# A change to a kernel

A Trainium2 kernel in raw Bass. Each change is traced through the code before it is run; then its result is given, and at the end why.

## The inputs

From the reference program:

~~~python
kernel_name = 'mk_xattn_ffn_d4_seqx_r8_a664a6'
~~~

The reference program's inputs, by name, type and shape:

~~~text
x: float32 [8, 128, 128]
ctx_1024: float32 [8, 128, 128]
mask_Bx1xSxS2_bk0: bool [8, 1, 128, 128]
L0_xattn_Wq: float32 [128, 128]
L0_xattn_Wk: float32 [128, 128]
L0_xattn_Wv: float32 [128, 128]
L0_xattn_Wo: float32 [128, 128]
L0_ffn_Ws: float32 [128, 8]
L0_ffn_bs: float32 [8]
L0_ffn_W1: float32 [8, 128, 512]
L0_ffn_b1: float32 [8, 512]
L0_ffn_W2: float32 [8, 512, 128]
L0_ffn_b2: float32 [8, 128]
L1_xattn_W_q: float32 [128, 128]
L1_xattn_W_k: float32 [128, 128]
L1_xattn_W_v: float32 [128, 128]
L1_xattn_W_proj: float32 [128, 128]
L1_xattn_b_proj: float32 [128]
L1_ffn_w_gate: float32 [384, 128]
L1_ffn_w_up: float32 [384, 128]
L1_ffn_w_down: float32 [128, 384]
L2_xattn_Wq: float32 [128, 128]
L2_xattn_bq: float32 [128]
L2_xattn_Wkv: float32 [128, 256]
L2_xattn_bkv: float32 [256]
L2_xattn_Wo: float32 [128, 128]
L2_xattn_bo: float32 [128]
L2_ffn_centroids: float32 [8, 128]
L2_ffn_ln_g: float32 [8, 128]
L2_ffn_ln_b: float32 [8, 128]
L2_ffn_W1: float32 [8, 128, 512]
L2_ffn_b1: float32 [8, 512]
L2_ffn_W2: float32 [8, 512, 128]
L2_ffn_b2: float32 [8, 128]
L3_xattn_Wq: float32 [16, 128, 8]
L3_xattn_bq: float32 [16, 8]
L3_xattn_Wk: float32 [16, 128, 8]
L3_xattn_bk: float32 [16, 8]
L3_xattn_Wv: float32 [16, 128, 8]
L3_xattn_bv: float32 [16, 8]
L3_xattn_Wo: float32 [128, 128]
L3_xattn_bo: float32 [128]
L3_ffn_routers: float32 [4, 128, 16]
L3_ffn_W1: float32 [16, 128, 512]
L3_ffn_W2: float32 [16, 512, 128]
~~~

## The kernel

This version passes the check below. Parts that the changes do not touch are left out, as marked.

~~~python
import concourse.bass as bass
from concourse import mybir
from contextlib import ExitStack
F32 = mybir.dt.float32
BF16 = mybir.dt.bfloat16
I32 = mybir.dt.int32
U32 = mybir.dt.uint32
U8 = mybir.dt.uint8
ALU = mybir.AluOpType
ACT = mybir.ActivationFunctionType
AX = mybir.AxisListType
P = 128
B = 8
# ... lines 14 to 16 left out
HC = 8
HV = 4
# ... lines 19 to 23 left out
QC = QF // P
# ... lines 25 to 33 left out
ORDER = [g for n in range(GS) for g in (n, GS + 2 * n, GS + 2 * n + 1)]
ORDER8 = ORDER[0:3 * (E8 * SB // P)] + list(range(GS + 2 * (E8 * SB // P), NG))
CAP = 128
RW = P + 4
PAD_ID = B * P
OLD = [B, NG, NG, NG]
# ... lines 40 to 45 stand in the diff
MAGIC = 1.5 * 2.0 ** 23
QMAX = 32767.0
WMAX = 7.0
# ... lines 49 to 64 left out
        self.before, self.par = before, par
# ... lines 66 to 74 left out
def build(nc, a, out):
    ctx = ExitStack()
    with ctx:
        def sb(name, shape, dt=F32):
            return ctx.enter_context(nc.sbuf_tensor(name, shape, dt))
        sems = {}
        def S(name):
            if name not in sems:
                sems[name] = ctx.enter_context(nc.semaphore(name))
            return sems[name]
# ... lines 85 to 97 left out
        scr = sb("scr", [P, 3 * QC * B * P])
        PT = [scr[:, 0:2048].rearrange("p (c n) -> p c n", c=2), scr[:, 6144:8192].rearrange("p (c n) -> p c n", c=2)]
        QT = scr[:, 2048:4096].rearrange("p (c b q) -> p c b q", c=2, b=B)
        Km = scr[:, 4096:6144].rearrange("p (u c v k) -> p u c v k", u=KB, c=2, v=2)
# ... lines 102 to 107 stand in the diff
        prest = scr[:, 8896:8896 + B * E8].rearrange("p (e b) -> p e b", e=E8)
        ties = scr[:, 8960:8960 + 3 * B * E8].rearrange("p (n b e) -> p n b e", n=3, b=B)
        brow = scr[0:2 * 8, 4096:4096 + P].rearrange("p (h r) -> p h r", h=HC)
# ... lines 111 to 119 stand in the diff
        wv = sb("wv", [P, 4, D])
        wo = sb("wo", [P, 4, D])
        bcol = sb("bcol", [P, 8, 2])
# ... lines 123 to 125 left out
        identb = sb("identb", [P, P], BF16)
# ... lines 127 to 129 left out
        hmask = sb("hmask", [P, HC])
        hmask4 = sb("hmask4", [P, HV])
        hmask2 = sb("hmask2", [P, 2])
        ind = sb("ind", [P, 2, 2, HC * P], BF16)
# ... lines 134 to 136 left out
        mv = sb("mv", [P, B, 2])
        rstd = sb("rstd", [P, B])
# ... lines 139 to 146 left out
        nbd = scr[:, 8320:8320 + GD * (FC + 1) * NS].rearrange("p (q c u) -> p q c u", q=GD, c=FC + 1)
# ... lines 148 to 165 left out
        iot = scr[:, 8448:8448 + P].bitcast(I32)
# ... lines 167 to 174 left out
        jcmp = scr[0:1, 7040:7040 + NB * E16].rearrange("p (j e) -> p j e", j=NB)
# ... lines 176 to 186 left out
        hb = sb("hb", [P, F])
        oU = hb
        hs = sb("hs", [P, F])
# ... lines 190 to 195 stand in the diff
        enough = sb("enough", [P, 1], BF16)
        idx = sb("idx", [P, E8], I32)
        idxf = sb("idxf", [P, E8])
        rv = sb("rv", [P, E8])
        xn2 = scr[:, 2048:3072].rearrange("p (b d) -> p b d", b=B)
        toki = scr[:, 0:B * P].bitcast(I32)
        tokf = scr[:, 1024:1024 + B * P]
        oh = scr[:, 2048:4096].rearrange("p (a t) -> p a t", a=2)
        ohT = scr[0:E8, 1024:1024 + B * P]
# ... lines 205 to 208 left out
        W1d = [KTf[:, 0:2 * F], KTf[:, 2 * F:4 * F], scr[:, 7296:7296 + 2 * F],
               b2r[:, :, :].rearrange("p e d -> p (e d)")]
        W2d = [b1r[:, 2 * n:2 * n + 2, :].rearrange("p u f -> p (u f)") for n in range(4)]
        xsg = scr[:, 0:1024].rearrange("p (a d) -> p a d", a=XG)
        ysg = scr[:, 1024:1024 + NG * D].rearrange("p (a d) -> p a d", a=NG)
        yt = scr[:, 3072:4096].rearrange("p (b d) -> p b d", b=B)
        lane1 = scr[:, 4096:4608].bitcast(BF16).rearrange("p (b s) -> p b s", b=B)
        hsg = scr[:, 4608:5632].rearrange("p (a f) -> p a f", a=2)
        hTg = scr[:, 5632:6656].rearrange("p (a f) -> p a f", a=2)
        group1 = scr[:, 6656:6656 + B * NG // 2].bitcast(BF16).rearrange("p (b g) -> p b g", b=B)
        tokg = scr[:, 6720:6720 + B * NG].bitcast(BF16).rearrange("p (b n g) -> p b n g", b=B, n=2)
        rows = scr[:, 0:NG * RW].rearrange("p (g c) -> p g c", g=NG)
        lanen = scr[:, 1600:2368].bitcast(BF16).rearrange("p (b s) -> p b s", b=NG)
        groupn = scr[:, 2368:2440].bitcast(BF16).rearrange("p (b g) -> p b g", b=NG)
        fromg = scr[:, 2440:2584].bitcast(BF16).rearrange("p (b n g) -> p b n g", b=NG, n=2)
        wg = scr[:, 2584:2800].bitcast(BF16).rearrange("p (b g n) -> p b g n", b=NG, n=3)
# ... lines 225 to 246 left out
        QG, QU, QV = (scr[:, QC * B * P * n:QC * B * P * (n + 1)].rearrange("p (c t) -> p c t", c=QC) for n in range(3))
# ... lines 248 to 250 left out
        psum = ctx.enter_context(nc.psum_tensor("psum", [P, 8, 512], F32))
        bank = [psum[:, n, :] for n in range(8)]
# ... lines 253 to 259 left out
        WU = 4
        def pair(u):
            return psum[:, u:u + 2, :].rearrange("p a n -> p (a n)")
        PAD = [("wq", 0, 0), ("wk", 0, 1), ("wq", 2, 2), ("wk", 2, 3), ("wq", 3, 4), ("wk", 3, 5)]
# ... lines 264 to 273 stand in the diff
            for i in tiles:
                for c in range(2):
                    pool.wait_ge(S("k_copied"), 4 * L + 2 * (i // 4) + c + 1)
# ... lines 277 to 281 left out
        def act_xnT(act, m):
            for n in range(2):
                act.wait_ge(S("xnT_ps"), 2 * m + n + 1)
                act.activation(xnT[:, 512 * n:512 * n + 512], bank[n], ACT.Copy).then_inc(S("xnT_copied"), 1)
        def act_attention(act, L):
            n0 = B * L
            def copies(dst, src_sem, done, row, which):
                for n in which:
                    h, c = n // 2, n % 2
                    act.wait_ge(S(src_sem), 4 * L + n + 1)
                    act.activation(dst[:, c, 4 * h:4 * h + 4, :].rearrange("p b k -> p (b k)"), bank[4 + n],
                                   ACT.Identity, bias=bcol[:, row, c:c + 1]).then_inc(S(done), 1)
            def exp(i, c):
# ... lines 295 to 297 left out
                act.activation(PT[i % 2][:, c, :], pair(WU), ACT.Exp, scale=SCALE
                               ).then_inc(S(f"exp{c}"), 1)
            def copy_oU(i):
# ... lines 301 to 303 left out
                act.activation(oU[:, :], bank[6], ACT.Copy).then_inc(S("oU_copied"), 1)
            def copy_oT(i):
                act.wait_ge(S("oT_ps"), n0 + i + 1)
                act.activation(oT[:, :], outs(i)[:, 0:P], ACT.Copy).then_inc(S("oT_copied"), 1)
            copies(KT, "k_ps", "k_copied", 4 + L, range(4))
            for n in range(2):
                act.wait_ge(S("xnT_ps"), 2 * XT[L] + n + 1)
                act.activation(xnT[:, 512 * n:512 * n + 512], bank[6 * n], ACT.Copy).then_inc(S("xnT_copied"), 1)
                copies(QT, "q_ps", "q_copied", L, range(2 * n, 2 * n + 2))
            for i in range(B + 2):
                if 1 < i < B:
                    copy_oT(i - 2)
                if i < B:
                    exp(i, 0)
# ... lines 318 to 321 left out
                if i < B:
                    exp(i, 1)
        def tile_stats(dve, tiles, src):
            for b in tiles:
                last = dve.bn_stats(stats[:, b, :], src[:, b, :])
            return last
        def part_variance(dve, link, n, i, last):
            link(dve, last)
            for b in PARTS[n][i]:
                last = dve.bn_aggr(mv[:, b, :], stats[:, b, :])
            last.then_inc(S("var_ready"), 1)
        def normalise_tiles(dve, n, i, src, dst, tiles):
            dve.wait_ge(S("rstd_ready"), part(n, i))
            for b in tiles:
                dve.tensor_scalar(dst[:, b, :], src[:, b, :], mv[:, b, 0:1], rstd[:, b:b + 1],
                                  ALU.subtract, ALU.mult).then_inc(S("xn_ready"), 1)
        def sum_and_normalise(dve, link, n, add):
            for i, tiles in enumerate(HALVES):
                add(i)
                part_variance(dve, link, n, i, tile_stats(dve, tiles, x))
            for i, tiles in enumerate(HALVES):
                normalise_tiles(dve, n, i, x, xn, tiles)
        def dve_values(dve, L):
            if L > 0:
                dve.wait_ge(S("ld_bo"), 16 * 5)
            for n in range(2):
# ... lines 348 to 350 left out
                if L in VB:
                    for b in range(4):
                        last = dve.tensor_tensor(dst[:, b], src[:, b],
                                                 bv[:, VB[L], :].rearrange("p (h d) -> p h d", h=H), ALU.add)
                else:
                    last = dve.tensor_copy(dst, src)
            last.then_inc(S("v_copied"), 1)
        def dve_attention(dve, link, L):
# ... lines 359 to 372 left out
            def zeros(i, c):
                dve.wait_ge(S(f"scores{c}"), n0 + i + 1)
                dve.tensor_scalar(ind[:, i % 2, c, :], pair(2 * c), 0.0, FILL, ALU.is_equal, ALU.mult
                                  ).then_inc(S(f"zeros{c}"), 1)
            def maxima(i, c):
                dve.wait_ge(S(f"masked{c}" if L == 0 else f"scores{c}"), n0 + i + 1)
                dve.tensor_reduce(Mp[:, HC * c:HC * c + HC, DH:DH + 1],
                                  pair(2 * c).rearrange("p (j k) -> p j k", j=HC), AX.X, ALU.max, negate=True
                                  ).then_inc(S(f"max{c}"), 1)
            def residual(i):
                dve.wait_ge(S("proj_ps"), n0 + i + 1)
                xi = x[:, i, :]
                ins = dve.tensor_tensor(xi, xi, outs(i)[:, P:2 * P], ALU.add)
                if L in OB:
# ... lines 387 to 402 stand in the diff
            maxima(0, 0)
            maxima(0, 1)
            shifted_queries(0)
            if L == 0:
                zeros(1, 0)
# ... lines 408 to 418 stand in the diff
                    else:
                        maxima(i + 1, 1)
                if i >= B:
                    dve.wait_ge(S("x_res"), n0 + i - 2)
                    last = tile_stats(dve, [i - 3], x)
                if i == B:
                    part_variance(dve, link, n, 0, last)
                    normalise(B - 1)
                if i == B + 1:
# ... lines 428 to 435 stand in the diff
                    shifted_queries(i + 1)
                if 2 < i < B:
                    dve.wait_ge(S("x_res"), n0 + i - 2)
                    last = tile_stats(dve, [i - 3], x)
                if i + 2 < B and L == 0:
# ... lines 441 to 448 stand in the diff
            part_variance(dve, link, n, 1, tile_stats(dve, [B - 1], x))
            normalise_tiles(dve, n, 1, x, xn, PARTS[n][1])
        def unread(pe, b, n):
            for _ in range(n):
                pe.matmul(bank[b], identb[:, :], spareb, start=True, stop=True)
        def unread_beside(pe, n):
            for _ in range(n):
                pe.matmul(bank[6][:, 256:512], identb[:, :], spareb[:, 0:256], start=False, stop=True, skip_group_check=True)
# ... lines 457 to 463 left out
                    ins.then_inc(S("xnT_ps"), 1)
        def pe_attention(pe, L):
# ... lines 466 to 472 stand in the diff
                pe.wait_ge(S("b2_folded"), 1)
            if L == 3:
                pe.wait_ge(S("y_ready"), M0.nb + M1.nb)
                pe.wait_ge(S("hT_copied"), M0.nb + M1.nb)
            def project(w, src, n):
                h, c = n // 2, n % 2
                return pe.matmul(bank[4 + n], w[:, L, HC * c:HC * c + HC, :].rearrange("p h r -> p (h r)"),
                                 src[:, 512 * h:512 * h + 512], start=True, stop=True)
            def phase(p, n):
                i, c = p // 2, p % 2
                j, d = (p - 3) // 2, (p - 3) % 2
                scoring, weighing = i < B, 0 <= j < B
                if n == 0:
# ... lines 486 to 489 left out
                    if weighing and d == 0:
# ... lines 491 to 493 left out
                    if weighing and d == 1:
# ... lines 495 to 497 left out
                if scoring:
                    for s in (n, n + 2):
                        rows = slice(32 * s, 32 * s + 32)
                        ins = pe.matmul(bank[2 * c + s // 2][:, 2 * P * n:2 * P * n + 2 * P], QT[rows, c, i, :],
                                        Km[rows, i % KB, c, :, :].rearrange("p v k -> p (v k)"),
                                        start=n == 0, stop=L > 1, skip_group_check=True)
                    if n == 1 and L != 1:
                        ins.then_inc(S(f"scores{c}"), 1)
                if weighing:
                    for v in range(2):
                        for s in (1 - n, 3 - n):
# ... lines 509 to 516 stand in the diff
                    return
                if scoring and L == 1:
                    for r in range(2):
                        ins = pe.matmul(bank[2 * c + r].rearrange("p (j k) -> p j k", j=4), identb[:, :],
# ... lines 521 to 531 stand in the diff
                pe.wait_ge(S(f"zeros{c}"), i + 1)
                for r in range(2):
                    ins = pe.matmul(bank[2 * c + r], identb[:, :], ind[:, i % 2, c, 512 * r:512 * r + 512],
                                    start=False, stop=True, skip_group_check=True)
                ins.then_inc(S(f"masked{c}"), 1)
            def turn_maxima(i):
                for c in range(2):
                    pe.wait_ge(S(f"max{c}"), n0 + i + 1)
                if i > 2:
                    pe.wait_ge(S("x_res"), n0 + i - 2)
                for c in range(2):
# ... lines 543 to 552 stand in the diff
                    h = HC * c + j
                    p, g = 32 * (h % 4), h // 4
                    ins = pe.matmul(bank[6][p:p + DH + 1, P * g:P * g + P], Va[:, i, h, :],
                                    PT[i % 2][:, c, P * j:P * j + P], start=True, stop=True)
# ... lines 557 to 640 left out
                    unread(pe, 7, 2)
                if i > 0:
                    turn_outputs(i - 1)
# ... lines 644 to 650 stand in the diff
            unread(pe, 0, 4)
            out_transpose(B - 1)
            unread(pe, 0, 2)
            out_project(B - 1)
            unread(pe, 0, 3)
        def steps(nb, first, last, step):
            for j in range(first, last):
                step(j, j % 2, lambda d, j=j: 0 <= j + d < nb)
        def expert(eng, m, j):
            return j
        def pe_blocks(pe, m, pick):
# ... lines 662 to 680 left out
            def combine(j, p):
                pe.wait_ge(S("y_ready"), n0 + j + 1)
                for b in range(B):
                    ins = pe.matmul(bank[6 + b // 4][:, P * (b % 4):P * (b % 4) + P], oh[:, p, P * b:P * b + P],
                                    ys[:, p, :], start=False, stop=True, skip_group_check=True)
# ... lines 686 to 695 left out
            def step(j, p, ok):
# ... lines 697 to 709 left out
        def act_blocks(act, m):
# ... lines 711 to 716 left out
            def step(j, p, ok):
# ... lines 718 to 720 left out
        def dve_blocks(dve, link, m, hots, chosen):
# ... lines 722 to 732 left out
            def hidden(j):
                e = expert(dve, m, j)
                dve.wait_ge(S("h_ps"), n0 + j + 1)
                bias = b1r[:, bass.ds(e, 1), :].rearrange("p a f -> p (a f)")
                if due(n0 + j):
                    dve.wait_ge(S("h_ready"), n0 + j)
                dve.tensor_tensor(hb[:, :], bank[1], bias, ALU.add).then_inc(S("hb_ready"), 1)
            def outputs(j, p):
                e = expert(dve, m, j)
                bias = b2r[:, e, :]
# ... lines 743 to 748 left out
                dve.tensor_tensor(ys[:, p, :], bank[3][:, 0:D], bias, ALU.add).then_inc(S("y_ready"), 1)
            def step(j, p, ok):
# ... lines 751 to 762 left out
            steps(m.nb, -1, m.nb + 1, step)
# ... lines 764 to 784 left out
        def dve_softmax(dve, link, k, E, bias=None):
            v = lambda t: t[:, 0:B * E].rearrange("p (b e) -> p b e", b=B)
            dve.wait_ge(S("logits"), k.logits + 1)
            if bias is None:
                link(dve, dve.tensor_copy(lg[:, 0:B * E], bank[4][:, 0:B * E]))
            else:
                link(dve, dve.tensor_tensor(v(lg), v(bank[4]), bias.unsqueeze(1).to_broadcast([P, B, E]), ALU.add))
            link(dve, dve.tensor_reduce(r1[:, 0:B].unsqueeze(2), v(lg), AX.X, ALU.max))
            dve.tensor_tensor(v(lg), v(lg), r1[:, 0:B].unsqueeze(2).to_broadcast([P, B, E]), ALU.subtract
                              ).then_inc(S("logits_shifted"), 1)
            dve.wait_ge(S("logits_exp"), k.exps + 1)
            link(dve, dve.tensor_reduce(r1[:, 0:B].unsqueeze(2), v(lt), AX.X, ALU.add))
# ... lines 797 to 802 left out
        def pe_choice(pe):
            pe_xnT(pe, 1, "xn_ready", B)
            unread(pe, 5, 3)
            pe_logits(pe, M0, rw[:, 0, :], E8)
            pe_later_weights(pe)
            pe.wait_ge(S("probs"), 1)
# ... lines 809 to 829 stand in the diff
            def pick(e):
                pe.wait_ge(S("pick_step"), e + 3)
                if e > 1:
# ... lines 833 to 842 left out
            pe_blocks(pe, M0, pick)
        def dve_choice(dve, link):
            dve_softmax(dve, link, M0, E8, bs8[:, :]).then_inc(S("probs"), 1)
# ... lines 846 to 873 stand in the diff
            limits = bank[4][:, P:2 * P].rearrange("p (e k) -> p e k", e=E8)[:, :, 0].unsqueeze(1).to_broadcast([P, B, E8])
            dve.tensor_tensor(over[:, :, 0, :], prob1, limits, ALU.is_gt)
            dve.tensor_tensor(over[:, :, 1, :], prob1, limits, ALU.is_equal).then_inc(S("pick_step"), 1)
            dve.wait_ge(S("pick_ps"), 2)
            ahead = bank[5][:, 0:P].rearrange("p (b g e) -> p b g e", b=B, g=2)
            link(dve, dve.tensor_scalar(c1[:, 0:E8], bank[5][:, 256:256 + E8], -1.0, float(CAP), ALU.mult, ALU.add))
# ... lines 880 to 886 left out
            def hots(e):
                for b in range(B):
                    ins = dve.tensor_scalar(hot[:, e, b, :], lanes[:, :], ties[:, 2, b, e:e + 1], None, ALU.is_equal)
                ins.then_inc(S("pick_step"), 1)
            def chosen(e):
                c = bank[5 - e % 2][:, 320 + 5 * e:325 + 5 * e]
                dve.wait_ge(S("pick_ps"), e + 3)
                dve.tensor_reduce(idxf[:, e:e + 1], c[:, 0:2], AX.X, ALU.add)
                dve.tensor_reduce(rv[:, e:e + 1], c[:, 2:5], AX.X, ALU.add)
# ... lines 896 to 907 left out
            sum_and_normalise(dve, link, XL[1], add)
        def pool_choice(pool, link):
            def gather(j):
                p = j % 2
                if due(j - 1):
# ... lines 913 to 920 stand in the diff
                             ).then_inc(S("tokens_numbered"), 1)
            pool.tensor_scalar(tv[:, :, :, 0], blank[:, 0, 0:B].unsqueeze(1).to_broadcast([P, E8, B]), float(B * P), None,
                               ALU.subtract)
# ... lines 924 to 927 left out
            link(pool, pool.tensor_tensor(prest, p, tv[:, :, :, 2], ALU.subtract))
            link(pool, pool.tensor_copy(tv[:, :, :, 3], prest))
            link(pool, pool.tensor_tensor(prest, prest, tv[:, :, :, 3], ALU.subtract))
# ... lines 931 to 935 left out
        def dve_quantised_weights(dve, link):
# ... lines 937 to 940 left out
            link(dve, dve.tensor_reduce(wsc[:, :].unsqueeze(2), v, AX.X, ALU.max, apply_absolute_value=True))
# ... lines 942 to 945 left out
            link(dve, dve.tensor_scalar(flat, flat, MAGIC, MAGIC, ALU.add, ALU.subtract))
            dve.tensor_tensor(v, v, wide(wsc), ALU.mult).then_inc(S("wq4"), 1)
        def pe_later_weights(pe):
# ... lines 949 to 951 left out
            ins.then_inc(S("late_ps"), 1)
# ... lines 953 to 955 left out
            ins.then_inc(S("late_ps"), 1)
            pe.wait_ge(S("wq4"), 1)
            pe.wait_ge(S("xnT_copied"), 4)
            for n in range(3):
                for t in range(QC):
                    ins = pe.transpose(bank[[0, 1, 5][n]][:, P * t:P * t + P], wqr[:, n, P * t:P * t + P], ident[:, :])
                ins.then_inc(S("late_ps"), 1)
        def act_later_weights(act):
            act.wait_ge(S("late_ps"), 1)
            for n, dst in enumerate((wq[:, 1, :, 0:DH], wk[:, 1, :, 0:DH])):
                act.activation(dst, bank[2][:, P * n:P * n + P].rearrange("p (h d) -> p h d", h=H), ACT.Copy)
            act.activation(wv[:, 1, :], bank[2][:, 2 * P:3 * P], ACT.Copy)
            act.activation(wo[:, 1, :], bank[2][:, 3 * P:4 * P], ACT.Copy).then_inc(S("late_copied"), 1)
            act.wait_ge(S("late_ps"), 2)
            act.activation(lnT[:, :, :].rearrange("p n e -> p (n e)"), bank[3][:, 0:2 * E8], ACT.Copy)
            act.activation(nb1[:, FC, :], bank[3][:, 0:E8], ACT.Copy)
            act.activation(rw[:, 1, :], bank[3][:, 2 * E8:3 * E8], ACT.Copy).then_inc(S("late_copied"), 1)
# ... lines 973 to 981 stand in the diff
            if unit is not None:
                link(dve, dve.tensor_scalar(am[:, 4:5], unit, 1.0 / QMAX, None, ALU.mult))
            dst = scale_of(k)
            dve.wait_ge(S("max_all_ps"), k + 1)
            link(dve, dve.tensor_reduce(am[:, 5:6], bank[7][:, 0:P], AX.X, ALU.max))
# ... lines 987 to 999 left out
        def dve_quantised(dve, link):
# ... lines 1001 to 1003 left out
            dve.tensor_reduce(am[:, 6:7], xn[:, :, :].rearrange("p b d -> p (b d)"), AX.X, ALU.max,
# ... lines 1005 to 1009 left out
            dve.tensor_scalar(h0, h0, MAGIC, None, ALU.subtract).then_inc(S("xnT_copied"), 1)
            dve.wait_ge(S("act_scaled"), 1)
            dve.tensor_scalar(h1, h1, MAGIC, None, ALU.subtract).then_inc(S("xnT_copied"), 1)
            def row_max_products(which):
                for n in range(6):
                    dve.wait_ge(S("gu_ps"), 6 * which + n + 1)
                    c, k, h = GU[n] if which == 0 else GU[n // 2 + 3 * (n % 2)]
                    last = dve.tensor_reduce(rs[:, n:n + 1], bank[k], AX.X, ALU.max, apply_absolute_value=True)
                link(dve, last)
                dve.tensor_reduce(am[:, 6:7], rs[:, 0:6], AX.X, ALU.max).then_inc(S("row_max"), 1)
            row_max_products(0)
            qg = dve_scale(dve, link, 1, qx[:, 0:1])
            for c in range(2):
                dve.tensor_scalar(QG[:, c, :].rearrange("p (h n) -> p h n", h=2), psum[:, PAIRS[c], :], qg[:, 1:2], MAGIC,
# ... lines 1024 to 1026 left out
            for c in range(QC):
# ... lines 1028 to 1030 left out
                link(dve, dve.scalar_tensor_tensor(v, v, MAGIC, QG[:, c, :], ALU.subtract, ALU.mult))
                last = dve.tensor_reduce(rs[:, c:c + 1], v, AX.X, ALU.max, apply_absolute_value=True)
            link(dve, last)
            dve.tensor_reduce(am[:, 6:7], rs[:, 0:QC], AX.X, ALU.max).then_inc(S("row_max"), 1)
            link(dve, dve.tensor_scalar(rs[:, 8:9], qg[:, 0:1], 2.0 ** -16, None, ALU.mult))
            qv = dve_scale(dve, link, 3, rs[:, 8:9])
            for c in range(QC):
# ... lines 1038 to 1045 left out
                last = dve.tensor_reduce(rs[:, c:c + 1], v, AX.X, ALU.max, apply_absolute_value=True)
            link(dve, last)
            dve.tensor_reduce(am[:, 6:7], rs[:, 0:QC], AX.X, ALU.max).then_inc(S("row_max"), 1)
            link(dve, dve.tensor_tensor(rs[:, 9:10], qv[:, 0:1], qu[:, 0:1], ALU.mult))
            qw = dve_scale(dve, link, 4, rs[:, 9:10])
            for c in range(2):
                v = QV[:, c, :]
                link(dve, dve.tensor_scalar(v, v, qw[:, 1:2], MAGIC, ALU.mult, ALU.add))
                dve.tensor_scalar(v, v, MAGIC, None, ALU.subtract).then_inc(S("o_whole"), 1)
# ... lines 1055 to 1060 left out
        def act_quantised(act):
# ... lines 1062 to 1069 left out
            act.activation(QG[:, 2, :].rearrange("p (h n) -> p h n", h=2), psum[:, PAIRS[2], :], ACT.Identity,
                           scale=qg[:, 1:2], bias=magic).then_inc(S("gate2_taken"), 1)
            act.wait_ge(S("gate_taken"), 1)
            act.activation(QG[:, 0, :], QG[:, 0, :], ACT.Identity, bias=unmagic).then_inc(S("act_step"), 1)
            for c in range(QC):
# ... lines 1075 to 1078 left out
                act.activation(QV[:, c, :], QG[:, c, :], ACT.Sigmoid, scale=qg[:, 0:1]).then_inc(S("act_step"), 1)
# ... lines 1080 to 1083 left out
            for c in range(QC):
                act.activation(QU[:, c, :].rearrange("p (h n) -> p h n", h=2), psum[:, PAIRS[c], :], ACT.Identity,
                               scale=scale_of(2)[:, 1:2], bias=magic).then_inc(S("up_taken"), 1)
            b1p = bank[6][:, 0:FC * E8].rearrange("p (c e) -> p c e", c=FC)
            act.wait_ge(S("b1_folded_ps"), 1)
            act.activation(b1rows, bank[6][0:E8, :], ACT.Copy).then_inc(S("b1_copied"), 1)
# ... lines 1090 to 1092 left out
            act.activation(b1z[:, :, :, E8 - 1], b1p, ACT.Copy).then_inc(S("b1_copied"), 1)
# ... lines 1094 to 1100 left out
            act.activation(QV[:, 2, :], QV[:, 2, :], ACT.Identity, bias=unmagic).then_inc(S("act_scaled"), 1)
            act.wait_ge(S("b2_folded_ps"), 1)
            act.activation(b2p[:, :], bank[6][0:E8, P:P + D], ACT.Copy).then_inc(S("b2_folded"), 1)
        def pool_quantised(pool):
# ... lines 1105 to 1108 left out
            for c in range(1, QC):
                pool.wait_ge(S("gate_taken" if c == 1 else "gate2_taken"), 2 if c == 1 else 1)
                pool.tensor_scalar(QG[:, c, :], QG[:, c, :], MAGIC, None, ALU.subtract).then_inc(S("gate_whole"), 1)
            for c in range(QC):
                pool.wait_ge(S("up_taken"), c + 1)
                pool.tensor_scalar(QU[:, c, :], QU[:, c, :], MAGIC, None, ALU.subtract).then_inc(S("up_whole"), 1)
        def pe_quantised(pe):
# ... lines 1116 to 1150 left out
            pe.wait_ge(S("late_copied"), 5)
# ... lines 1152 to 1175 left out
            for c in range(QC):
# ... lines 1177 to 1180 left out
                for b in range(B):
                    ins = pe.matmul(bank[b // 4][:, P * (b % 4):P * (b % 4) + P], QV[:, c, P * b:P * b + P],
                                    wqT[:, 2, P * c:P * c + P], start=c == 0 and b % 4 == 0, stop=c == QC - 1,
                                    skip_group_check=True)
# ... lines 1185 to 1224 left out
        def sp_rows(sp, li):
            for g in range(NG):
                sp.wait_ge(S("y_ready"), chain_group(li, g) + 1)
                sp.dma_start(rows_to[li][P * g:P * g + P, :], rows[:, g, :]).then_inc(S("rows_stored"), 16)
# ... lines 1229 to 1250 left out
        def act_routed(act):
            act_xnT(act, M1.xt)
            for n in range(2):
                act.wait_ge(S("ohT_ps"), n + 1)
                act.activation(ohT[:, 512 * n:512 * n + 512], bank[6 + n][0:E8, :], ACT.Copy).then_inc(S("ohT_copied"), 1)
            for n, dst in enumerate((hs, hT)):
                act.wait_ge(S("bias_ps"), n + 1)
                act.activation(dst[:, :], bank[6 + n], ACT.Copy).then_inc(S("bias_copied"), 1)
            act.wait_ge(S("ld_e2"), 16 * (1 + FC))
            def hidden(g):
# ... lines 1261 to 1264 left out
                act.activation(hsg[:, g % 2, :], bank[1 + g % 2], ACT.Copy).then_inc(S("h_ready"), 1)
            def outputs(g):
                act.wait_ge(S("y_ps"), chain_group(-1, g) + 1)
                act.activation(ysg[:, g, :], bank[[5, 7][g % 2]][:, 0:D], ACT.Copy).then_inc(S("y_ready"), 1)
            act_steps(act, -1, hidden, outputs)
        def act_layer(act, li):
# ... lines 1271 to 1285 left out
            def outputs(g):
# ... lines 1287 to 1289 left out
                act.activation(rows[:, g, 0:D], bank[[5, 7][g % 2]][:, 0:D], ACT.Copy,
                               scale=wslot[:, ORDER[g]:ORDER[g] + 1]).then_inc(S("y_ready"), 1)
            act_steps(act, li, hidden, outputs)
        def pool_routed(pool):
# ... lines 1294 to 1317 left out
            for n, bias in enumerate((hs, hT)):
                pool.wait_ge(S("bias_copied"), n + 1)
                xv = flat(x[:, 4 * n:4 * n + 4, :])
                pool.tensor_tensor(xv, xv, bias[:, :], ALU.add).then_inc(S("x_plus"), 1)
# ... lines 1322 to 1492 left out
        def dve_layer(dve, link, li):
# ... lines 1494 to 1513 left out
            if li == 0:
                last = dve_choose(dve, link, li, 0, range(B))
            else:
# ... lines 1517 to 1519 left out
                last = dve_choose(dve, link, li, 1, range(FIRST, NG))
            last.then_inc(S("onehot"), 1)
# ... lines 1522 to 1535 left out
            with nc.allow_low_precision(reason="the sum of two whole numbers, written as a row's number"):
                dve.tensor_reduce(rowi[:, :].unsqueeze(2), bank[4][:, 256:256 + 2 * NG].rearrange("p (n g) -> p g n", n=2),
                                  AX.X, ALU.add).then_inc(S("rowi_ready"), 1)
# ... lines 1539 to 1657 left out
        def pe_layer(pe, li):
# ... lines 1659 to 1661 left out
            def turn_rows(g):
                n = chain_group(li, g)
                pe.wait_ge(S("y_ready"), n + 1)
                pe.transpose(bank[[5, 7][g % 2]][:, P:2 * P], rows[:, g, 0:D], ident[:, :]).then_inc(S("yT_ps"), 1)
# ... lines 1666 to 1747 left out
        def _(sp):
# ... lines 1749 to 1763 left out
            sp.dma_start(mask8[:, :, :], a["mask_Bx1xSxS2_bk0"].rearrange("b a q k -> q (a b) k")
                         ).then_inc(S("ld_mask"), 16)
# ... lines 1766 to 1806 left out
            sp.wait_ge(S("late_ps"), 5)
# ... lines 1808 to 1828 left out
        def _(pool):
# ... lines 1830 to 1850 left out
            pool_rstd(pool, link, XL[0], 0)
            link(pool, pool.affine_select(out=hmask[:, :], in_=hmask[:, :], compare_op=ALU.is_ge, fill=0.0, base=0,
                                          pattern=[[-ROWS, HC]], channel_multiplier=1))
            link(pool, pool.affine_select(out=hmask[:, :], in_=hmask[:, :], compare_op=ALU.is_ge, fill=0.0,
                                          base=ROWS - 1, pattern=[[ROWS, HC]], channel_multiplier=-1))
            link(pool, pool.tensor_tensor(hmask4[:, :], hmask[:, 0:HV], hmask[:, HV:HC], ALU.add))
            pool.tensor_tensor(hmask2[:, :], hmask4[:, 0:2], hmask4[:, 2:4], ALU.add)
            pool.wait_ge(S("ident_ready"), 1)
            pool.tensor_copy(identb[:, :], ident[:, :]).then_inc(S("consts"), 1)
# ... lines 1860 to 1864 left out
            link(pool, pool.affine_select(out=tri[:, :], in_=tri[:, :], compare_op=ALU.is_gt, fill=0.0, base=0,
# ... lines 1866 to 1877 left out
            for n, spare_rows in enumerate((B * P, NG * P)):
# ... lines 1879 to 1886 left out
            for L in range(4):
                first = 1 if L == 3 else 0
                pool_attention(pool, L, range(first))
                if L > 0:
                    for i in range(2):
# ... lines 1892 to 1901 stand in the diff
                    pool.wait_ge(S("ld_w"), 16 * (len(PAD) - 2))
                    pad(PAD[2:])
                    pool_choice(pool, link)
# ... lines 1905 to 1914 left out
        def _(act):
            act.dma_start(x[:, :, :], a["x"].rearrange("b p d -> p b d")).then_inc(S("ld_x"), 16)
            for n, k in enumerate(["L0_xattn_Wq", "L0_xattn_Wk"]):
                act.dma_start(wraw[:, n, :], a[k]).then_inc(S("ld_w0"), 16)
            for n in range(2):
                act.wait_ge(S("ctx_ps"), n + 1)
                act.activation(ctxT[:, 512 * n:512 * n + 512], bank[n], ACT.Copy).then_inc(S("ctx_copied"), 1)
            act.wait_ge(S("bcol_ps"), 1)
            act.activation(bcol[:, :, :].rearrange("p n c -> p (n c)"), bank[2][:, 0:16], ACT.Copy
                           ).then_inc(S("bcol_copied"), 1)
            for L in range(4):
                act_attention(act, L)
                if L == 0:
# ... lines 1928 to 1934 stand in the diff
                if L == 2:
                    act_routed(act)
# ... lines 1937 to 1990 left out
XL = [0, 2, 4, 7]
# ... lines 1992 to 2013 left out
~~~

## The check

Each version is built for the chip and then run in the instruction-level simulator with its race detector on. The run must end, and the outputs must be finite and agree with the reference within bounds. A version can fail by a data race, a semaphore race, a deadlock, NaN or inf, wrong values, a read of memory that it has not written, or a refusal by the build. The simulator fills memory that was never written with NaN and refuses most reads of bytes that still belong to an earlier tile.

## Change 1, to the kernel above

~~~diff
--- before.py
+++ after.py
@@ -40,6 +40,7 @@
 FIRST = NG - 3
 NT = 4
 BITS = [26, 22, 18, 14, 10, 6, 2, 0]
+WHOLE = 5
 FILL = -(2.0 ** 100)
 SCALE = float(DH) ** -0.5
 EPS = 1e-5
@@ -102,6 +103,7 @@
         hot = scr[:, 4096:8192].bitcast(BF16).rearrange("p (e b s) -> p e b s", e=E8, b=B)
         probs = scr[:, 4096:5120].rearrange("p (b e k) -> p b e k", b=B, e=E8)
         prob1 = probs[:, :, :, 0]
+        probsT = scr[:, 2048:2048 + B * P]
         same = scr[:, 9152:9216].bitcast(BF16)
         above = scr[:, 8192:8704].bitcast(BF16)
         tv = scr[:, 8704:8704 + E8 * B * 5 // 2].bitcast(BF16).rearrange("p (e b n) -> p e b n", e=E8, b=B)
@@ -111,9 +113,6 @@
         craw = scr[:, 0:B * D].rearrange("p (b d) -> p b d", b=B)
         fill = sb("fill", [P, B, P], BF16)
         spareb = fill[:, 0:4, :].rearrange("p b k -> p (b k)")
-        unmasked = sb("unmasked", [P, B], BF16)
-        eps1 = sb("eps1", [P, B])
-        keepT = sb("keepT", [P, B, P], BF16)
         mask8 = sb("mask8", [P, B, P], U8)
         wq = sb("wq", [P, 4, H, ROWS])
         wk = sb("wk", [P, 4, H, ROWS])
@@ -190,6 +189,8 @@
         hT = sb("hT", [P, F])
         ys = sb("ys", [P, 2, D])
         kv = sb("kv", [P, len(BITS)], I32)
+        kvm = sb("kvm", [P, WHOLE])
+        lowf = sb("lowf", [P, 2])
         tbits = sb("tbits", [P, 4], I32)
         low, base, delta, cand = (tbits[:, n:n + 1] for n in range(4))
         cnt = sb("cnt", [P, 1])
@@ -264,10 +265,7 @@
         def pool_rstd(pool, link, n, i):
             t = slice(PARTS[n][i].start, PARTS[n][i].stop)
             pool.wait_ge(S("var_ready"), part(n, i))
-            if n == XL[1]:
-                link(pool, pool.tensor_tensor(rstd[:, t], mv[:, t, 1], eps1[:, t], ALU.add))
-            else:
-                link(pool, pool.tensor_scalar(rstd[:, t], mv[:, t, 1], EPS, None, ALU.add))
+            link(pool, pool.tensor_scalar(rstd[:, t], mv[:, t, 1], EPS, None, ALU.add))
             pool.tensor_tensor(rstd[:, t], rstd[:, t], half[:, t], ALU.pow).then_inc(S("rstd_ready"), 1)
         def pool_attention(pool, L, tiles):
             n0 = B * L
@@ -387,16 +385,9 @@
                     link(dve, ins)
                     ins = dve.tensor_tensor(xi, xi, bo[:, OB[L], :], ALU.add)
                 ins.then_inc(S("x_res"), 1)
-            def mask_exp(i, c):
-                dve.wait_ge(S(f"exp{c}"), n0 + i + 1)
-                e = PT[i % 2][:, c, :].rearrange("p (h q) -> p h q", h=HC)
-                dve.scalar_tensor_tensor(e, e, 2.0, keepT[:, i, :].unsqueeze(1).to_broadcast([P, HC, P]), ALU.min, ALU.mult
-                                         ).then_inc(S("masked_exp"), 1)
             n = XL[L] + 1
             if L < 3:
                 dve_values(dve, L)
-            if L == 1:
-                dve.wait_ge(S("late_copied"), 6)
             if L == 0:
                 zeros(0, 0)
                 zeros(0, 1)
@@ -408,11 +399,9 @@
             maxima(1, 0)
             for i in range(B + 2):
                 if L == 0 and i == B - 1:
-                    dve.wait_ge(S("fill_ready"), 1)
-                    with nc.allow_low_precision(reason="a maximum of two values that 16 bits hold"):
-                        link(dve, dve.tensor_reduce(unmasked[:, :].unsqueeze(2), fill[:, :, :], AX.X, ALU.max))
-                    dve.tensor_tensor(fill[:, :, :], fill[:, :, :], unmasked[:, :].unsqueeze(2).to_broadcast([P, B, P]),
-                                      ALU.subtract).then_inc(S("fill_ready"), 1)
+                    dve.wait_ge(S("ld_mask"), 16)
+                    dve.tensor_scalar(fill[:, :, :], mask8[:, :, :], 1.0, -FILL, ALU.subtract, ALU.mult
+                                      ).then_inc(S("fill_ready"), 1)
                 if i + 1 < B:
                     if L == 0:
                         zeros(i + 1, 1)
@@ -428,8 +417,6 @@
                     normalise_tiles(dve, n, 0, x, xn, range(0, 6))
                 if i > 1:
                     residual(i - 2)
-                if i < B and L == 1:
-                    mask_exp(i, 0)
                 if i + 1 < B:
                     if L == 0:
                         maxima(i + 1, 1)
@@ -441,8 +428,6 @@
                     zeros(i + 2, 0)
                 if 0 < i < B:
                     normalise(i - 1)
-                if i < B and L == 1:
-                    mask_exp(i, 1)
                 if i + 2 < B:
                     maxima(i + 2, 0)
             dve.wait_ge(S("x_res"), n0 + B)
@@ -466,7 +451,7 @@
             n0 = B * L
             if L == 1:
                 pe.wait_ge(S("ld_wv"), 64)
-                pe.wait_ge(S("fill_ready"), 2)
+                pe.wait_ge(S("fill_ready"), 1)
                 pe.wait_ge(S("w_pad"), len(PAD))
                 pe.wait_ge(S("late_copied"), 1)
             if L == 2:
@@ -509,8 +494,8 @@
                             rows = slice(32 * s, 32 * s + 32)
                             k = P * (2 * (1 - n) + v)
                             ins = pe.matmul(bank[WU + s // 2][:, k:k + P], Km[rows, j % KB, d, v, :], Qa[rows, d, :],
-                                            start=n == 0 and v == 0, stop=L > 0, skip_group_check=True)
-                    if n == 1 and L > 0:
+                                            start=n == 0 and v == 0, stop=L > 1, skip_group_check=True)
+                    if n == 1 and L > 1:
                         ins.then_inc(S(f"weights_ps{d}"), 1)
                 if n == 0:
                     ins.then_inc(S("half_phase"), 1)
@@ -521,11 +506,16 @@
                                         fill[:, i, :].unsqueeze(1).to_broadcast([P, 4, P]),
                                         start=False, stop=True, skip_group_check=True)
                     ins.then_inc(S(f"scores{c}"), 1)
-                if weighing and L == 0:
+                if weighing and L < 2:
                     for r in range(2):
-                        for v in range(HV):
-                            k = P * (HV * r + v)
-                            ins = pe.matmul(bank[WU + r][:, P * v:P * v + P], ind[:, j % 2, d, k:k + P], identb[:, :],
+                        if L == 0:
+                            for v in range(HV):
+                                k = P * (HV * r + v)
+                                ins = pe.matmul(bank[WU + r][:, P * v:P * v + P], ind[:, j % 2, d, k:k + P], identb[:, :],
+                                                start=False, stop=True, skip_group_check=True)
+                        else:
+                            ins = pe.matmul(bank[WU + r].rearrange("p (j k) -> p j k", j=4), fill[:, j, :],
+                                            identb[:, :].unsqueeze(1).to_broadcast([P, 4, P]),
                                             start=False, stop=True, skip_group_check=True)
                     ins.then_inc(S(f"weights_ps{d}"), 1)
             def mask_zeros(i, c):
@@ -543,10 +533,7 @@
                     ins = pe.transpose(bank[7][:, P * c:P * c + P], Mpf[:, P * c:P * c + P], ident[:, :])
                 ins.then_inc(S("max_ps"), 1)
             def attend(i, c):
-                if L == 1:
-                    pe.wait_ge(S("masked_exp"), 2 * i + c + 1)
-                else:
-                    pe.wait_ge(S(f"exp{c}"), n0 + i + 1)
+                pe.wait_ge(S(f"exp{c}"), n0 + i + 1)
                 if c == 0 and i > 0:
                     pe.wait_ge(S("oU_copied"), n0 + i)
                 for j in range(HC):
@@ -644,7 +631,7 @@
             attend(B - 1, 1)
             out_transpose(B - 2)
             if L == 0:
-                pe.wait_ge(S("fill_ready"), 2)
+                pe.wait_ge(S("fill_ready"), 1)
             unread(pe, 0, 2)
             turn_outputs(B - 1)
             out_project(B - 2)
@@ -809,21 +796,18 @@
             for b in range(B):
                 ins = pe.transpose(bank[6 + b // 4][:, P * (b % 4):P * (b % 4) + P],
                                    probs[:, b, :, :].rearrange("p e k -> p (e k)"), ident[:, :])
-            ins.then_inc(S("probsT"), 1)
-            pe.wait_ge(S("fill_ready"), 2)
-            pe.wait_ge(S("late_copied"), 2)
-            for b in range(B):
-                ins = pe.matmul(bank[2 + b // 4][:, P * (b % 4):P * (b % 4) + P], fill[:, b, :], identb[:, :], start=True, stop=True)
-            ins.then_inc(S("late_ps"), 1)
+                if b % 4 == 3:
+                    ins.then_inc(S("probsT"), 1)
             pe.wait_ge(S("tokens_numbered"), 2)
+            pe.wait_ge(S("late_copied"), 5)
             for r in range(len(BITS)):
                 pe.wait_ge(S("enough"), r + 1)
-                pe.matmul(bank[4][:, 64 + r:65 + r], same[:, :], enough[:, :], start=True, stop=True
+                pe.matmul(bank[4 + r % 2][:, 400 + r:401 + r], same[:, :], enough[:, :], start=True, stop=True
                           ).then_inc(S("digit_ps"), 1)
             pe.wait_ge(S("pick_step"), 1)
             pe.transpose(bank[4][:, P:2 * P], low.bitcast(F32).to_broadcast([P, P]), ident[:, :]
                          ).then_inc(S("pick_ps"), 1)
-            pe.wait_ge(S("late_copied"), 6)
+            pe.wait_ge(S("late_copied"), 5)
             pe.wait_ge(S("pick_step"), 2)
             pe_prefix(pe, E16).then_inc(S("pick_ps"), 1)
             pe.wait_ge(S("tokens_numbered"), 3)
@@ -846,28 +830,44 @@
             for r, bit in enumerate(BITS):
                 dve.tensor_scalar(kv[:, r:r + 1], iotp[:, :], ROWS - 1 if r + 1 < len(BITS) else 3, bit,
                                   ALU.bitwise_and, ALU.logical_shift_left)
-            link(dve, dve.memset(low, 0))
-            rows = psum[:, 6:8, :].rearrange("p a n -> p (a n)")
-            dve.wait_ge(S("probsT"), 1)
-            for r, bit in enumerate(BITS):
-                step = 2.0 ** bit
-                last = r + 1 == len(BITS)
-                limit = kv[:, 0:1] if r == 0 else cand
-                link(dve, dve.tensor_scalar(above, rows, limit.bitcast(F32), None, ALU.is_ge, ALU.add,
+            link(dve, dve.memset(lowf[:, 0:1], 0.0))
+            for r in range(WHOLE):
+                last = dve.tensor_scalar(kvm[:, r:r + 1], kv[:, r + 1:r + 2], -2.0 ** BITS[r], None, ALU.add)
+            link(dve, last)
+            digit = lambda r: bank[4 + r % 2][:, 400 + r:401 + r]
+            dve.wait_ge(S("late_copied"), 7)
+            def test(r, limit):
+                link(dve, dve.tensor_scalar(above, probsT, limit.bitcast(F32), None, ALU.is_ge, ALU.add,
                                             accum_out=cnt[:, :]))
-                dve.tensor_scalar(enough[:, :], cnt[:, :], CAP - 0.5, 0.25 if last else step, ALU.is_ge, ALU.mult
-                                  ).then_inc(S("enough"), 1)
-                if not last:
+                dve.tensor_scalar(enough[:, :], cnt[:, :], CAP - 0.5, 0.25 if r + 1 == len(BITS) else 2.0 ** BITS[r],
+                                  ALU.is_ge, ALU.mult).then_inc(S("enough"), 1)
+            limit = kv[:, 0:1]
+            for r in range(WHOLE):
+                test(r, limit)
+                if r > 0:
+                    link(dve, dve.scalar_tensor_tensor(lowf[:, 0:1], digit(r - 1), -2.0 ** BITS[r - 1], lowf[:, 0:1], ALU.add, ALU.add))
+                link(dve, dve.tensor_tensor(lowf[:, 1:2], lowf[:, 0:1], kvm[:, r:r + 1], ALU.add))
+                dve.wait_ge(S("digit_ps"), r + 1)
+                link(dve, dve.tensor_tensor(cand, digit(r), lowf[:, 1:2], ALU.add))
+                limit = cand
+            r = WHOLE
+            test(r, cand)
+            link(dve, dve.scalar_tensor_tensor(lowf[:, 0:1], digit(r - 1), -2.0 ** BITS[r - 1], lowf[:, 0:1], ALU.add, ALU.add))
+            link(dve, dve.tensor_scalar(lowf[:, 1:2], lowf[:, 0:1], -2.0 ** BITS[r], None, ALU.add))
+            dve.wait_ge(S("digit_ps"), r + 1)
+            link(dve, dve.tensor_tensor(low, digit(r), lowf[:, 1:2], ALU.add))
+            link(dve, dve.tensor_tensor(cand, low, kv[:, r + 1:r + 2], ALU.bitwise_or))
+            for r in range(WHOLE + 1, len(BITS)):
+                test(r, cand)
+                if r + 1 < len(BITS):
                     link(dve, dve.tensor_tensor(base, low, kv[:, r + 1:r + 2], ALU.bitwise_or))
                 dve.wait_ge(S("digit_ps"), r + 1)
-                link(dve, dve.tensor_scalar(delta, bank[4][:, 64 + r:65 + r], -step, None, ALU.add))
-                if not last:
+                link(dve, dve.tensor_scalar(delta, digit(r), -2.0 ** BITS[r], None, ALU.add))
+                if r + 1 < len(BITS):
                     link(dve, dve.tensor_tensor(cand, base, delta, ALU.bitwise_or))
-                ins = dve.tensor_tensor(low, low, delta, ALU.bitwise_or)
-                if last:
-                    ins.then_inc(S("pick_step"), 1)
+                    link(dve, dve.tensor_tensor(low, low, delta, ALU.bitwise_or))
                 else:
-                    link(dve, ins)
+                    dve.tensor_tensor(low, low, delta, ALU.bitwise_or).then_inc(S("pick_step"), 1)
             dve.memset(psum[:, 6:8, :], 0.0).then_inc(S("sums_clear"), 1)
             over = ohb[:, 0:B * E16].rearrange("p (b g e) -> p b g e", b=B, g=2)
             dve.wait_ge(S("pick_ps"), 1)
@@ -913,8 +913,6 @@
                     pool.wait_ge(S("xsT_ps"), j - 1)
                 pool.indirect_dma_start(xs[:, p, :], None, xn_d[:, :], bass.IndirectOffsetOnAxis(idx[:, j:j + 1], 0)
                                         ).then_inc(S(f"gathered{p}"), 16)
-            pool.wait_ge(S("fill_ready"), 2)
-            link(pool, pool.tensor_scalar(eps1[:, :], unmasked[:, :], -2.0 ** 20, EPS, ALU.mult, ALU.add))
             link(pool, pool.iota(toki, [[1, B * P]], 0, 0))
             pool.tensor_copy(tokf, toki).then_inc(S("tokens_numbered"), 1)
             pool.tensor_copy(same.rearrange("p (e k) -> p e k", e=HC), hmask[:, :].unsqueeze(2).to_broadcast([P, HC, ROWS])
@@ -973,9 +971,10 @@
             for n in range(3):
                 act.wait_ge(S("late_ps"), n + 3)
                 act.activation(wqT[:, n, :], bank[[0, 1, 5][n]][:, 0:QF], ACT.Copy).then_inc(S("late_copied"), 1)
-        def act_keep(act):
-            act.wait_ge(S("late_ps"), 6)
-            act.activation(keepT[:, :, :], psum[:, 2:4, :].rearrange("p a (b q) -> p (a b) q", b=4), ACT.Copy, scale=-1.0 / FILL, bias=1.0).then_inc(S("late_copied"), 1)
+        def act_probs(act):
+            for n in range(2):
+                act.wait_ge(S("probsT"), n + 1)
+                act.activation(probsT[:, 512 * n:512 * n + 512], bank[6 + n], ACT.Copy).then_inc(S("late_copied"), 1)
         def scale_of(k):
             return qs[:, k, :] if k < 3 else qo[:, k - 3, :]
         def dve_scale(dve, link, k, unit=None):
@@ -1892,10 +1891,6 @@
                         pool_rstd(pool, link, XL[L], i)
                     pool.wait_ge(S("xn_ready"), XR[L] + B)
                 pool_attention(pool, L, range(first, B))
-                if L == 0:
-                    pool.wait_ge(S("ld_mask"), 16)
-                    pool.tensor_scalar(fill[:, :, :], mask8[:, :, :], 1.0, -FILL, ALU.subtract, ALU.mult
-                                       ).then_inc(S("fill_ready"), 1)
                 for i in range(2):
                     pool_rstd(pool, link, XL[L] + 1, i)
                 if L == 0:
@@ -1928,7 +1923,7 @@
                     act_xnT(act, 1)
                     act_softmax(act, M0, E8)
                     act_later_weights(act)
-                    act_keep(act)
+                    act_probs(act)
                     act_blocks(act, M0)
                 if L == 1:
                     act_quantised(act)
~~~

### Trace

1. Hunks in order.
   - `WHOLE = 5` is added.
   - `probsT = scr[:, 2048:3072]` is a new view; `unmasked`, `eps1`, `keepT` go; `kvm` [P,5] and `lowf` [P,2] arrive.
   - `pool_rstd` loses its `XL[1]` case.
   - `mask_exp` and the DVE wait `late_copied` 6 go.
   - `fill` is now written once, by DVE at L=0, i=7, after `ld_mask`.
   - PE waits on `fill_ready` drop from 2 to 1.
   - L=1 weights receive `fill` through PE in banks 4 and 5, and `weights_ps` moves to that matmul.
   - `attend` waits on `exp` in every layer, no longer on `masked_exp`.
   - `pe_choice` posts `probsT` twice, puts digits at `bank[4 + r % 2][:, 400 + r]`, and waits `late_copied` 5.
   - The search uses fp32 for six digits.
   - Pool loses its fill write, a wait and `eps1`.
   - `act_keep` becomes `act_probs`.

2. Semaphore totals. `act_later_weights` gives `late_copied` 1 to 5 and `act_probs` gives 6 and 7, all from ACT in order. DVE waits 7, PE waits 5. `late_ps` ends at 5; the printed SP wait asks for 5, and ACT's largest is n+3 = 5. `fill_ready` ends at 1, with waits of 1. `masked_exp` has neither a printed waiter nor an increment left. Is there a cycle? PE posts `probsT` after `pe_later_weights` and `probs`; ACT reaches the copies after `late_ps` 5; DVE then opens `enough`. The old DVE wait on `probsT` already sat behind the same PE work. No cycle appears.

3. `probsT` bytes: columns 2048..3071 also serve `QT`, `xn2` and `oh`. L0's `QT` was read by PE scoring, earlier on PE than the transposes that post `probsT`, and by DVE's `shifted_queries`, earlier on DVE than the `probs` that PE waits for before those transposes. ACT writes bank 6 into 0:512 after `probsT` 1 (b=3) and bank 7 after 2 (b=7). PE fills bank 7 while ACT reads bank 6, which are different banks. DVE reads only after 7. `toki` and `tokf` end at 2048. The writers of `oh` and `xn2` are left out; a one-hot of chosen tokens needs indices that follow the search, but those lines are unseen.

4. Banks 6 and 7 are cleared by `dve.memset(psum[:, 6:8, :]...)`. DVE has passed `late_copied` 7, so ACT has finished both banks and PE's transposes precede that. The clear is ordered.

5. Digit banks. Bank 5 held the `wqr` transposes in columns 0:384; PE waits `late_copied` 5 before r=0, so ACT is done. Can DVE and PE meet in a bank? r=0: PE writes bank 4 column 400 after `enough` 1; DVE computes `lowf[:, 1:2]` in SBUF, then waits `digit_ps` 1. r=1: after `enough` 2, PE writes bank 5 while DVE reads `digit(0)` in bank 4. r=2: PE bank 4, DVE `digit(1)` bank 5. r=5: PE bank 5, DVE `digit(4)` bank 4. For r=6 and 7 DVE reads only after `digit_ps`. Alternation keeps them apart. Each digit matmul has start=True, which clears bits and not data, so `digit(r-1)` survives. The threshold transpose into bank 4 waits `pick_step` 1, after the last digit read.

6. `enough` is rewritten by `test(r)` only after `digit_ps` r, so PE has read it. At r=6 the wait for 6 was passed in the WHOLE block. `cnt`, `lowf`, `cand`, `base`, `low` and `delta` pass through `link` before each dependent read. In the last trip only `low` leaves, with `pick_step`. `kv` writes precede the linked memset of `lowf`, and `kvm` is linked through `last`. The missing memset of `low` matters only if it is read early; its first access is the write `dve.tensor_tensor(low, digit(r), lowf[:, 1:2], ALU.add)`.

7. Arithmetic. The digit sum is (d+1)·2^BITS[r]. r=0: cand = (d+1)2^26 + 0 + kv[1] − 2^26 = d·2^26 + kv[1]. r=1: `lowf` becomes d0·2^26, and cand adds d1·2^22 + kv[2]. r=4: `kvm[:,4]` = kv[5] − 2^10, cand a multiple of 2^6 below 2^30, so 24 bits, exact in fp32. r=5: low = digit(5) + lowf − 2^6, again a multiple of 64 below 2^30. Then kv[6] (bits 2..5) is OR-ed. r=6 and r=7 keep the old integer form; the last gives 4·(d+1)·0.25 − 1 = d. Probabilities are at most 0x3F800000, below 2^30. Every sum is exact. The Trainium skill's VectorE page puts the exactness limit for integer operands at 2^24; these are multiples of 64 or more with at most 24 significant bits, and `kv` values have four.

8. Operand legality: `scalar_tensor_tensor` has one PSUM tensor and one SBUF tensor, within the PSUM page's limit of one PSUM tensor input. `above` is SBUF bf16 and `probsT` SBUF fp32. ACT copies fp32 bits unchanged for later `is_equal`.

9. Does the new `fill` write race with `spareb` readers? DVE writes at the top of i=7. In i=6 it passed `maxima(7, 1)`, i.e. `masked1` 8, which PE posts after using tile 7's keys, so Pool's tile 7 is already behind it. The DVE position is the one the old second write had, and the masked wait covers what Pool had waited for. Afterwards PE waits `fill_ready` 1 before `unread(pe, 0, 2)` and again at L=1. The loop's unread conditions are partly left out. Values: (mask−1)·2^100 is 0 or −2^100, exact in bf16.

10. L=1 weights. Phase n=0 writes columns 256:512 of banks 4 and 5 with start at v=0; n=1 writes 0:256 on clear bits, so overwrites; all bits are then set. The mask matmul has lhsT `fill[:, j, :]` (q by k) and rhs the identity repeated 4 times, giving out[k, j', q] = fill[q, k]. Output partitions are keys, as `Km` is stationary. The orientation is right, start=False accumulates, and `weights_ps{d}` is posted once per (j, d) at n=1, matching the exp count.

11. Fully masked rows, which `unmasked` and `eps1` served: scores become s − 2^100 = −2^100, the negated maximum is +2^100, the weight sum s + 2^100 rounds to 2^100, and adding −2^100 gives 0. exp gives 1 for each key, uniform, as a large finite fill in a reference yields. Other terms are 0·2^100 = 0, so no NaN. Partly masked rows: the max is over kept keys and masked ones give exp(−huge) = 0. Dropping `mask_exp` loses nothing.

12. Pool's removed wait stood before `iota(toki)`, over `PT[0]`. `pool_rstd(..., XL[0]+1, 1)` waits for variances that follow the last residual, hence all `proj_ps` and all attends. Still ordered. Bank 2 and 3 reuse after `late_copied` 5: their last ACT reads were for 1 and 2.

13. Weighing: no fault was found. The riskiest new access is the late read `digit(r - 1)` beside PE's write, closed by `bank[4 + r % 2]`; next is ACT's write of scr 2048:3072, closed for DVE by `dve.wait_ge(S("late_copied"), 7)`. Unseen users of that region remain the residual doubt. The forecast is a pass.

Verdict before the run: it passes the check (chance of passing: 83 in 100).

### Result

The version passed the check. It also gave the right result on a Trainium2 chip.

## Why change 1 passed

A near version failed with a data race:

~~~text
PsumBankConflict: PSUM bank conflict (core 0): PE WRITE(psum) and the earlier DVE READ(psum) both use PSUM bank 4, partitions 0-31, and nothing orders them: the earlier instruction is DVE instruction #149 and engine PE is only synchronized with DVE instructions through #148.
Prior Instruction I-3877 : DVE TensorScalarPtr out=[dt.float32@lowf_set:[[2, 128], [1, 1]]] in=[dt.float32@psum_set+2112:[[4096, 128], [1, 1]], -67108864, dt.float32@lowf_set:[[2, 128], [1, 1]]] op0=AluOpType.add reverse0=False op1=AluOpType.add reverse1=False apply_transpose=False is_tensor_scalar_addr=False is_scalar_tensor_tensor=True is_tensor_tensor_scan=False negate_second_output=False  update:S[dve_step]++1
[cut]
~~~

From that version to this one:

~~~diff
--- before.py
+++ after.py
@@ -800,7 +800,8 @@
                     ins.then_inc(S("probsT"), 1)
             pe.wait_ge(S("tokens_numbered"), 2)
+            pe.wait_ge(S("late_copied"), 5)
             for r in range(len(BITS)):
                 pe.wait_ge(S("enough"), r + 1)
-                pe.matmul(bank[4][:, 64 + r:65 + r], same[:, :], enough[:, :], start=True, stop=True
+                pe.matmul(bank[4 + r % 2][:, 400 + r:401 + r], same[:, :], enough[:, :], start=True, stop=True
                           ).then_inc(S("digit_ps"), 1)
             pe.wait_ge(S("pick_step"), 1)
@@ -834,5 +835,5 @@
                 last = dve.tensor_scalar(kvm[:, r:r + 1], kv[:, r + 1:r + 2], -2.0 ** BITS[r], None, ALU.add)
             link(dve, last)
-            digit = lambda r: bank[4][:, 64 + r:65 + r]
+            digit = lambda r: bank[4 + r % 2][:, 400 + r:401 + r]
             dve.wait_ge(S("late_copied"), 7)
             def test(r, limit):
~~~

Each search trip from r=1 to r=5 lets PE and DVE run side by side. `test(r, limit)` posts `enough` r+1, and PE may then write digit r. DVE meanwhile executes `scalar_tensor_tensor(lowf[:, 0:1], digit(r - 1), ...)`, which reads the previous digit.

The near version kept every digit in `bank[4][:, 64 + r:65 + r]`. Its message reports a DVE read at `psum_set+2112`, which is 4·512 + 64: bank 4, column 64, so `digit(0)`. The constant -67108864 is -2^26, so the trip is r=1. PE is synchronized only through #148, and the read is #149. The PE write is likely digit 1 in column 65. The columns differ, but the PSUM page says to guard by bank × quadrant, since a different address in the same bank still collides.

Here `bank[4 + r % 2]` sends digit 1 to bank 5 while DVE reads bank 4. Digit 2 returns to bank 4 only after `enough` 3, which DVE posts after that read and the linked ops behind it. The parity holds up to r=5. At r=6 and 7 DVE reads a digit only after `digit_ps`, and PE's next write waits for a later post.

Using bank 5 brings in ACT, which copies the `wqr` transposes from its columns 0:384. `pe.wait_ge(S("late_copied"), 5)` before the loop orders those reads first.

The trace in hindsight. The forecast was right. Step 5 decided it: it ran r=0, 1, 2 and 5 and placed the late read and PE's write in opposite banks, with `late_copied` 5 covering ACT's use of bank 5. Steps 3 and 9 rested partly on left-out lines: the writers of `oh` and `xn2`, and some unread conditions. The pass settles those doubts for the simulator's check. The separate correct chip run supports the values there, but proves no ordering by itself.

To carry over. When a PSUM read is moved past the increment that releases the next matmul, check that the read and the matmul use different banks or quadrants, not merely different columns, or that something else orders them. Then check who last used the bank that is brought in.
